# A change to a kernel

A Trainium2 kernel in raw Bass. Each change is traced through the code before it is run; then its result is given, and at the end why.

## The inputs

From the reference program:

~~~python
kernel_name = 'mk_prb_d2_jaxref_r8_19a2d9'
~~~

The reference program's inputs, by name, type and shape:

~~~text
L0_attn_x: float32 [8, 512, 128]
L0_attn_w_in: float32 [384, 128]
L0_attn_b_in: float32 [384]
L0_attn_w_out: float32 [128, 128]
L0_attn_b_out: float32 [128]
L0_ffn_weight_q: int8 [128, 128]
L0_ffn_weight_scale: float32 [128]
L0_ffn_bias: float32 [128]
L1_attn_Wk: float32 [128, 128]
L1_attn_bk: float32 [128]
L1_attn_Wq: float32 [128, 128]
L1_attn_bq: float32 [128]
L1_attn_Wv: float32 [128, 128]
L1_attn_bv: float32 [128]
L1_ffn_norm_scale: float32 [128]
L1_ffn_w_router: float32 [8, 128]
L1_ffn_w_up: float32 [8, 512, 128]
L1_ffn_w_down: float32 [8, 128, 256]
~~~

## The kernel

This version passes the check below. Parts that the changes do not touch are left out, as marked.

~~~python
from contextlib import ExitStack
import concourse.bass as bass
from concourse import mybir
F32 = mybir.dt.float32
BF16 = mybir.dt.bfloat16
I32 = mybir.dt.int32
U32 = mybir.dt.uint32
ALU = mybir.AluOpType
ACT = mybir.ActivationFunctionType
AX = mybir.AxisListType
P = 128
NB = 8
T = 512
NT = T // P
# ... lines 15 to 17 left out
HP = P // 2
NS = T // HP
HG = 4
STEPS = NA // HG
# ... lines 22 to 32 left out
NA_BANKS = 3
RING = 3
# ... lines 35 to 42 left out
def layer0(nc, ctx, x, w_inT, b_in, bv, w_outT, b_out, wqT, wscale, fbias, x1_dram, buf, later):
    parts_dram = nc.dram_tensor("parts_dram", [NB, 2, 2, NTERM, HP, T], BF16).ap()
    base_dram = nc.dram_tensor("base_dram", [NB, P, NT, P], F32).ap()
    def sb(name, shape, dt=F32):
        return ctx.enter_context(nc.sbuf_tensor(name, shape, dt))
    def sem(name):
        return ctx.enter_context(nc.semaphore(name))
# ... lines 50 to 52 left out
    wq = sb("wq", [P, P], BF16)
# ... lines 54 to 61 left out
    ident = buf["ident"]
# ... lines 63 to 84 left out
    xnT = [sb(f"xnT{i}", [P, T]) for i in range(2)]
# ... lines 86 to 99 left out
    x1s, dma_x1 = buf["x1s"], buf["x1_stored"]
    A = [ctx.enter_context(nc.psum_tensor(f"A{i}", [P, 512], F32)) for i in range(NA_BANKS)]
    SB = [ctx.enter_context(nc.psum_tensor(f"SB{i}", [P, 512], F32)) for i in range(NB_BANKS)]
    PV = ctx.enter_context(nc.psum_tensor("PV", [P, 512], F32))
    misc = ctx.enter_context(nc.psum_tensor("misc", [P, 512], F32))
# ... lines 105 to 108 left out
    dve_const dve_bn dve_ag dve_amax dve_xs dve_xr dve_ffn dve_max dve_mp dve_bv dve_rec dve_ctx dve_x1
    act_bq act_xnT act_xqT act_qf act_q1 act_kf act_k1 act_exp act_v act_pv act_mT act_ctxT
    pe_xnT pe_q pe_k pe_xqT pe_ffn pe_v pe_A pe_B pe_PV pe_mT pe_ctx pe_ctxT pe_out pe_bv""".split()
    s = {n: sem(n) for n in names}
    (dma_w, dma_rows, dma_x, dma_base_r, dma_base_w, dma_pq, dma_pk, dma_stack, dma_m, dma_later, pool_later,
     pool_const, dve_fill, pool_rs, pool_ve, pool_xn, pool_t1, pool_t2, pool_xq, pool_b0, pool_b1, pool_b2,
     pool_rq, pool_q2, pool_q3, pool_rk, pool_k2, pool_k3,
     dve_const, dve_bn, dve_ag, dve_amax, dve_xs, dve_xr, dve_ffn, dve_max, dve_mp, dve_bv, dve_rec, dve_ctx, dve_x1,
     act_bq, act_xnT, act_xqT, act_qf, act_q1, act_kf, act_k1, act_exp, act_v, act_pv, act_mT, act_ctxT,
     pe_xnT, pe_q, pe_k, pe_xqT, pe_ffn, pe_v, pe_A, pe_B, pe_PV, pe_mT, pe_ctx, pe_ctxT, pe_out, pe_bv) = (
# ... lines 119 to 124 left out
    block = ctx.enter_context(nc.Block())
    @block.sync
    def _(sp):
# ... lines 128 to 133 left out
        def store_parts(g, which):
            tile, runs, done, ready = ((qp, QRUNS, dma_pq, pool_q3), (kp, KRUNS, dma_pk, pool_k3))[which]
            sp.wait_ge(ready, g + 1)
            for par in range(2):
                for n, count, part, width in runs:
                    src = tile[HP * par:HP * par + HP, part:part + width, :]
                    if width < count:
                        src = src.to_broadcast([HP, count, T])
                    sp.dma_start(parts_dram[g, which, par, n:n + count].rearrange("n r t -> r n t"), src)\
                        .then_inc(done, 16)
        def load(g):
            pg = g % RING
            if g >= RING:
                sp.wait_ge(pe_B, SLOTS * (g - RING + 1))
            for which, tile, stored in ((0, Qs, dma_pq), (1, Ks, dma_pk)):
                sp.wait_ge(stored, PARTS * (g + 1))
                for par in range(2):
                    r0 = HP * par
                    sp.dma_start(tile[pg][r0:r0 + MROW].rearrange("r a t -> r (a t)"),
                                 parts_dram[g, which, par].rearrange("n (d a) t -> (n d) (a t)", a=NA))\
                        .then_inc(dma_stack, 16)
        def place_max(step):
            hg, pg = step % STEPS, step // STEPS % RING
# ... lines 157 to 159 left out
            for par in range(2):
                r0 = HP * par + MROW
                sp.dma_start(Qs[pg][r0:r0 + 2, HG * hg:HG * hg + HG, :].rearrange("r a (s q) -> r (a s) q", q=HP),
# ... lines 163 to 170 left out
        for row, src in ((ws_row, wscale), (bo_row, b_out), (fb_row, fbias)):
            sp.dma_start(row[:], src.partition_broadcast(P)).then_inc(dma_rows, 16)
# ... lines 173 to 193 left out
            place_max(STEPS * b + 1)
            if b > 0:
                sp.wait_ge(dve_x1, b)
                sp.dma_start(x1v[b - 1], x1s[:]).then_inc(dma_x1, 16)
            if g + 1 < NB:
                load_x(g + 1)
            if g < NB:
                store_parts(g, 0)
                store_parts(g, 1)
            if b + 1 < NB:
                place_max(STEPS * b + 2)
            if g < NB:
                load(g)
                sp.wait_ge(pool_b2, g + 1)
                sp.dma_start(base_dram[g], base2[:]).then_inc(dma_base_w, 16)
        sp.wait_ge(dma_x1, 16 * 2)
# ... lines 210 to 216 stand in the diff
        sp.wait_ge(dve_x1, NB)
        sp.dma_start(x1v[NB - 1], x1s[:]).then_inc(dma_x1, 16)
        sp.wait_ge(dma_later, 16 * (2 + len(later)))
    @block.gpsimd
    def _(pool):
        pool.memset(ident[:], 0.0).then_inc(pool_const, 1)
        pool.memset(mhalf[:], -0.5).then_inc(pool_const, 1)
        pool.memset(ident16[:], 0.0).then_inc(pool_const, 1)
        pool.memset(band[:], 0.0).then_inc(pool_const, 1)
        pool.wait_ge(pool_const, 4)
        for m in (ident, ident16):
            pool.affine_select(out=m[:], in_=m[:], compare_op=ALU.not_equal, fill=1.0, base=0,
                               pattern=[[-1, P]], channel_multiplier=1).then_inc(pool_const, 1)
        for half in range(2):
            pool.wait_ge(pool_const, 6 + 2 * half)
            near = band[HP * half:HP * half + HP, 0:HP]
# ... lines 233 to 238 left out
        def rstd_of(g):
            pool.wait_ge(dve_ag, NT * (g + 1))
            pool.tensor_scalar(veps[:], mv[:, :, 1], 1e-5, None, ALU.add).then_inc(pool_ve, 1)
            pool.wait_ge(pool_ve, g + 1)
            pool.tensor_tensor(rstd[:], veps[:], mhalf[:], ALU.pow).then_inc(pool_rs, 1)
        def norm(g):
            pool.wait_ge(pool_rs, g + 1)
            if g > 0:
                pool.wait_ge(pe_xnT, g)
# ... lines 248 to 250 left out
            for i in range(NT):
                pool.tensor_scalar(xn[:, i, :], xb[:, i, :], mv[:, i, 0:1], rstd[:, i:i + 1],
                                   ALU.subtract, ALU.mult).then_inc(pool_xn, 1)
        def base_x(g):
# ... lines 255 to 257 left out
            pool.tensor_tensor(base0[:], xb[:], xn[:], ALU.add).then_inc(pool_b0, 1)
        def quant_scale(g):
# ... lines 260 to 262 left out
            for i in range(NT):
                pool.tensor_scalar(t1[:, i, :], xn[:, i, :], xrec[:, i:i + 1], MAGIC, ALU.mult, ALU.add)\
# ... lines 265 to 275 left out
        def base_bias(g):
# ... lines 277 to 279 left out
            pool.tensor_tensor(base1[:], base0[:], bsum_row[:].unsqueeze(1).to_broadcast([P, NT, P]), ALU.add)\
                .then_inc(pool_b1, 1)
        def base_ffn(g):
# ... lines 283 to 286 left out
            pool.tensor_tensor(base2[:], base1[:], ffn[:], ALU.add).then_inc(pool_b2, 1)
# ... lines 288 to 313 left out
        pool.wait_ge(dve_const, 2)
# ... lines 315 to 339 left out
        for dst, value in ((buf["tri"], 1.0), (buf["ones"], 1.0), (buf["mhalf"], -0.5)):
            pool.memset(dst[:], value).then_inc(pool_later, 1)
        pool.wait_ge(pool_later, 3)
        pool.affine_select(out=buf["tri"][:], in_=buf["tri"][:], compare_op=ALU.is_gt, fill=0.0, base=0,
                           pattern=[[1, P]], channel_multiplier=-1).then_inc(pool_later, 1)
    @block.scalar
    def _(act):
        act.wait_ge(dma_w, 32)
        SC = float(HD) ** -0.5
        act.activation(bq_col[:], b_col[:, 0:1], ACT.Copy, scale=SC).then_inc(act_bq, 1)
        def evac_xnT(g):
            act.wait_ge(pe_xnT, g + 1)
            act.activation(xnT[g % 2][:], misc[:], ACT.Copy).then_inc(act_xnT, 1)
        def evac_q(g):
            act.wait_ge(pe_q, g + 1)
# ... lines 355 to 363 left out
        def evac_k(g):
            act.wait_ge(pe_k, g + 1)
# ... lines 366 to 372 left out
        def evac_xqT(g):
            act.wait_ge(pe_xqT, g + 1)
            act.activation(xqT[:], misc16, ACT.Copy).then_inc(act_xqT, 1)
        def evac_mT(step):
# ... lines 377 to 379 left out
            act.activation(mT[:, step % 2, :], misc16[0:2 * UNITS, 0:P], ACT.Copy).then_inc(act_mT, 1)
# ... lines 381 to 388 left out
        def evac_pv(step):
# ... lines 390 to 392 left out
            act.activation(cs[:, step % STEPS, :], PV[:], ACT.Copy).then_inc(act_pv, 1)
        def evac_v(g, odd, par):
            act.wait_ge(pe_v, g + 1)
            if g < 2:
                act.wait_ge(dve_const, 8)
# ... lines 398 to 403 left out
            act.activation(out, vals[rows, :, par], ACT.Copy).then_inc(act_v, 1)
        def evac_ctxT(g):
            act.wait_ge(pe_ctxT, g + 1)
            act.activation(ctxT[:], misc[:], ACT.Copy).then_inc(act_ctxT, 1)
# ... lines 408 to 451 left out
    def _(dve):
# ... lines 453 to 462 left out
        def scales(g):
# ... lines 464 to 466 left out
            nc.vector.tensor_scalar(xscale[:], amax[:], 1e-6, 1.0 / 127.0, ALU.max, ALU.mult).then_inc(dve_xs, 1)
            dve.wait_ge(dve_xs, g + 1)
            nc.vector.reciprocal(xrec[:], xscale[:]).then_inc(dve_xr, 1)
        def ffn_out(g, i):
# ... lines 471 to 475 left out
            nc.vector.scalar_tensor_tensor(ffn[:, i, :], misc[:, i * P:(i + 1) * P], xscale[:, i:i + 1],
                                           ws_row[:], ALU.mult, ALU.mult).then_inc(dve_ffn, 1)
        def maxima(step, n):
# ... lines 479 to 484 left out
            nc.vector.tensor_tensor_reduce(scores_of, scores_of, band[:, skip:skip + w], -1.0, 3e38, ALU.add, ALU.min,
                                           mneg[:, step % 2, col:col + 1]).then_inc(dve_max, 1)
        def max_parts(step):
# ... lines 488 to 492 left out
            nc.vector.tensor_reduce(upper, mneg[:, par, :].unsqueeze(2), AX.X, ALU.max).then_inc(dve_mp, 1)
            dve.wait_ge(dve_mp, 2 * step + 1)
            nc.vector.tensor_tensor(lower, mneg[:, par, :], upper, ALU.subtract).then_inc(dve_mp, 1)
        def context(g, half, bank):
# ... lines 497 to 503 left out
            nc.vector.tensor_tensor(ctxn[:, 2 * half:2 * half + 2, :].rearrange("p q (h d) -> p (q h) d", d=HD),
                                    v[:, :, 0:HD], rec[:, half, :].unsqueeze(2).to_broadcast([P, 2 * H, HD]),
                                    ALU.mult).then_inc(dve_ctx, 1)
        def out_x1(g):
            dve.wait_ge(pe_out, g + 1)
# ... lines 509 to 511 left out
            nc.vector.tensor_tensor(x1s[:].rearrange("p i d -> p (i d)"), misc[:],
                                    base_r[:].rearrange("p i d -> p (i d)"), ALU.add).then_inc(dve_x1, 1)
# ... lines 514 to 523 left out
        nc.vector.tensor_copy(wq[:], wq8[:].bitcast(mybir.dt.int8)).then_inc(dve_const, 1)
        nc.vector.tensor_copy(bv_wide[:], bv_col[:].to_broadcast([P, P])).then_inc(dve_bv, 1)
        nc.vector.tensor_tensor(fb_row[:], bo_row[:], fb_row[:], ALU.add).then_inc(dve_bv, 1)
        dve.wait_ge(dve_bv, 2)
        dve.wait_ge(pe_bv, 1)
        nc.vector.tensor_tensor(bsum_row[:], PV[:, 0:P], fb_row[:], ALU.add).then_inc(dve_const, 1)
        dve.wait_ge(pool_const, 10)
        nc.vector.tensor_copy(ends16[:, 0, :], band[:, 0:HP]).then_inc(dve_const, 1)
        nc.vector.tensor_copy(ends16[:, 1, :], band[:, 4 * HP:5 * HP]).then_inc(dve_const, 1)
# ... lines 533 to 537 left out
        for i in range(2):
            nc.vector.memset(Va[i][:], 0.0).then_inc(dve_const, 1)
        dve.wait_ge(dve_const, 6)
        for par in range(2):
            rows, col = slice(HP * par, HP * par + HP), 2 * HD * par + HD
            for i in range(2):
                nc.vector.memset(Va[i][rows, :, :, col:col + 1], 1.0).then_inc(dve_const, 1)
# ... lines 545 to 587 left out
    def _(pe):
        def turn_xn(g, before):
            pe.wait_ge(pool_xn, NT * (g + 1))
            pe.wait_ge(*before)
            for i in range(NT):
                mm = nc.tensor.transpose(misc[:, i * P:(i + 1) * P], xn[:, i, :], ident[:])
            mm.then_inc(pe_xnT, 1)
        def project(g, which, done, before):
            pe.wait_ge(act_xnT, g + 1)
            pe.wait_ge(*before)
            nc.tensor.matmul(misc[:], w_in[:, which * P:(which + 1) * P], xnT[g % 2][:], start=True, stop=True)\
                .then_inc(done, 1)
        def values(g, before):
            pe.wait_ge(act_xnT, g + 1)
            pe.wait_ge(*before)
            for i in range(NT):
                mm = nc.tensor.matmul(misc[:, i * P:(i + 1) * P], xnT[g % 2][:, i * P:(i + 1) * P],
                                      w_in[:, 2 * P:3 * P], start=True, stop=True)
            mm.then_inc(pe_v, 1)
        def turn_xq(g, before):
            pe.wait_ge(pool_xq, g + 1)
            pe.wait_ge(*before)
            for i in range(NT):
                mm = nc.tensor.transpose(misc16[:, i * P:(i + 1) * P], xq[:, i, :], ident16[:])
            mm.then_inc(pe_xqT, 1)
        def ffn_mm(g, before):
            pe.wait_ge(act_xqT, g + 1)
            pe.wait_ge(*before)
            for i in range(NT):
                mm = nc.tensor.matmul(misc[:, i * P:(i + 1) * P], xqT[:, i * P:(i + 1) * P], wq[:],
                                      start=True, stop=True)
            mm.then_inc(pe_ffn, 1)
        def piece(step, n):
# ... lines 621 to 628 left out
            for r0 in (0, HP):
                rows = slice(r0, r0 + MROW)
                mm = nc.tensor.matmul(A[k % NA_BANKS][r0:r0 + HP, 0:w], Qs[b % RING][rows, a, HP * sub:HP * sub + HP],
                                      Ks[b % RING][rows, a, lo:lo + w], start=True, stop=True)
            mm.then_inc(pe_A, 1)
# ... lines 634 to 637 left out
        def scores(b, u):
# ... lines 639 to 651 left out
            for r0 in (0, HP):
# ... lines 653 to 658 left out
                mm = nc.tensor.matmul(ends, ident16[rows, rows], masks, start=False, stop=True, skip_group_check=True)
            mm.then_inc(pe_B, 1)
        def attend(step, sub):
# ... lines 662 to 667 left out
            for c in range(HG):
                mm = nc.tensor.matmul(PV[32 * c:32 * c + 32, lo:lo + w], Va[b % 2][:, sub, HG * hg + c, :],
                                      Pb[:, group % 4, c, 0:w], start=sub == 0, stop=True, skip_group_check=True,
                                      tile_position=(0, 32 * c))
            mm.then_inc(pe_PV, 1)
        def turn_ctx(g, half, bank, before):
            pe.wait_ge(act_pv, STEPS * (g + 1))
            pe.wait_ge(*before)
            for q in range(2):
                for hg in range(STEPS):
                    k, qb = 2 * q + hg, 2 * half + q
                    mm = nc.tensor.transpose(bank[:, k * P:(k + 1) * P], cs[:, hg, qb * P:(qb + 1) * P], ident[:])
            mm.then_inc(pe_ctx, 1)
        def turn_ctxn(g, before):
            pe.wait_ge(dve_ctx, 2 * (g + 1))
            pe.wait_ge(*before)
            for qb in range(NT):
                mm = nc.tensor.transpose(misc[:, qb * P:(qb + 1) * P], ctxn[:, qb, :], ident[:])
            mm.then_inc(pe_ctxT, 1)
        def out_mm(g):
            pe.wait_ge(act_ctxT, g + 1)
            for i in range(NT):
                mm = nc.tensor.matmul(misc[:, i * P:(i + 1) * P], ctxT[:, i * P:(i + 1) * P], w_out[:],
                                      start=True, stop=True)
            mm.then_inc(pe_out, 1)
# ... lines 693 to 698 left out
        project(0, 0, pe_q, (act_xnT, 1))
        project(0, 1, pe_k, (act_q1, 1))
        turn_xn(1, (act_k1, 1))
        project(1, 0, pe_q, (act_xnT, 2))
        project(1, 1, pe_k, (act_q1, 2))
        turn_xq(0, (act_k1, 2))
        pe.wait_ge(dve_const, 4)
# ... lines 706 to 716 left out
        for b in range(NB):
            g = b + 2
            for u in range(SLOTS):
# ... lines 720 to 738 left out
                if g < NB:
                    if u == 33:
                        turn_xn(g, (dve_x1, b) if b > 0 else (act_mT, 2))
                    if u == 37:
                        project(g, 0, pe_q, (act_xnT, g + 1))
                    if u == 43:
                        project(g, 1, pe_k, (act_q1, g + 1))
# ... lines 746 to 751 left out
                    for group in (first, first + 1):
                        if group >= 0:
                            attend(group // NS, group % NS)
        for sub in (NS - 2, NS - 1):
            attend(NSTEP - 1, sub)
        turn_ctx(NB - 1, 0, misc, (dve_x1, NB - 1))
        turn_ctx(NB - 1, 1, A[0], (dve_max, UNITS * NSTEP))
        turn_ctxn(NB - 1, (dve_ctx, 2 * NB))
        out_mm(NB - 1)
NE = 8
HID = 256
TOPK = 2
TOKENS = NB * T
ROW = P + 2
CAP = TOKENS + P
NTILES = -(-(TOKENS * TOPK + NE * (P - 1)) // P // 8) * 8
# ... lines 768 to 774 stand in the diff
    buf["tri"] = sb("tri", [P, P], BF16)
    buf["ones"] = sb("ones", [P, P], BF16)
    buf["mhalf"] = sb("mhalf", [P, NT])
    buf["xb"] = [sb(f"xb{i}", [P, NT, P]) for i in range(2)]
    buf["x1s"] = sb("x1s", [P, NT, P])
    buf["x1_stored"] = ctx.enter_context(nc.semaphore("x1_stored"))
    return buf
def layer1(nc, ctx, x1, buf, xs, x2b, tab, w_up, w_dn, w_up_in, w_dn_in):
    def sb(name, shape, dt=F32):
# ... lines 784 to 794 stand in the diff
    dest_i = sb("dest_i", [P, NT * TOPK], I32)
    dest = sb("dest", [P, NT * TOPK])
    tile_i = sb("tile_i", [1, NTILES], I32)
    tile_f = sb("tile_f", [1, NTILES])
    nine_i = sb("nine_i", [1, NE + 1], I32)
    nine_f = sb("nine_f", [1, NE + 1])
    upto = sb("upto", [1, NE, NE])
    padrow = sb("padrow", [P, ROW])
    stats = sb("l1_stats", [P, NT, 6])
    mv = sb("l1_mv", [P, NT, 2])
    arg = sb("l1_arg", [P, 2, NT])
    inv = [sb(f"l1_inv{i}", [P, 2, NT]) for i in range(2)]
    mhalves = sb("l1_mhalves", [P, 2, NT])
    xn = [sb(f"l1_xn{i}", [P, NT, P]) for i in range(2)]
    junk = sb("l1_junk", [P, NT, P])
    ssq = sb("l1_ssq", [P, NT])
    base = [sb(f"l1_base{i}", [P, NT, P]) for i in range(2)]
    xnT = sb("l1_xnT", [P, T])
# ... lines 813 to 820 left out
    sc = sb("sc", [P, NT, NE])
# ... lines 822 to 830 left out
    M = [sb(f"M{i}", [P, NT, NE], BF16) for i in range(2)]
    S = [sb(f"S{i}", [P, NE], BF16) for i in range(2)]
    msum = sb("msum", [P, NE])
    Re = sb("Re", [P, NT, NE])
    prod = sb("prod", [P, NT, TOPK, NE])
    posf = sb("posf", [P, NT, TOPK])
    pos = [sb(f"pos{i}", [P, NT, TOPK], U32) for i in range(2)]
    pay = [sb(f"pay{i}", [P, TOPK, NT, ROW]) for i in range(2)]
    cnt = sb("cnt", [P, NE])
    padp = sb("padp", [1, NE])
    padi = sb("padi", [1, NE], I32)
    nt_a = sb("nt_a", [P, NE])
    nt_f = sb("nt_f", [P, NE])
    cprod = sb("cprod", [1, NE, NE])
    cum = sb("cum", [1, NE])
    vals = sb("vals", [1, NE + 1])
    cx = sb("cx", [1, NE])
    le = sb("le", [1, NTILES, NE])
    et = sb("et", [1, NTILES])
    oh9 = sb("oh9", [1, NTILES, NE + 1])
    pv9 = sb("pv9", [1, NTILES, NE + 1])
# ... lines 852 to 865 stand in the diff
    act_pay1, act_pay2, act_up, act_sq, act_xnT, act_q, act_k, act_exp, act_em, act_bqs = (
# ... lines 867 to 874 stand in the diff
    RB = 11
    ISC = float(P) ** -0.5
    def batches(eng, body):
        body(0, 0, False, 0)
        with eng.Fori(0, (NB - 2) // 2) as i:
            body(2 * i + 1, 1, False, i + 1)
            body(2 * i + 2, 0, False, i + 1)
        body(NB - 1, 1, True, 0)
    block = ctx.enter_context(nc.Block())
    @block.sync
    def _(sp):
        def wait(sem, value):
            sp.wait_ge(sem, value)
            if not isinstance(value, int):
                sp.sem_inc(sp_passed)
        xv = x1.rearrange("b (p i) d -> b p i d", i=NT)
        wait(buf["x1_stored"], 16 * NB)
        sp.dma_start(w_up[:], w_up_in).then_inc(dma_up, 16)
        sp.dma_start(w_dn[:], w_dn_in).then_inc(dma_dn, 16)
        wait(dve_const, 2)
        sp.dma_start(xs[NE * CAP:NE * CAP + P, :], padrow[:]).then_inc(dma_pad_hw, 16)
        def body(g, p, last, prior):
            if not last:
                wait(pool_base, g + 1)
                if not (isinstance(g, int) and g == 0):
# ... lines 900 to 910 left out
    def _(pool):
        def wait(sem, value):
            pool.wait_ge(sem, value)
            if not isinstance(value, int):
                pool.sem_inc(pool_passed)
        def root_0():
            wait(dve_ag, NT)
            pool.tensor_scalar(arg[:, 0, :], mv[:, :, 1], 1e-5, None, ALU.add).then_inc(pool_ve, 1)
            wait(pool_ve, 1)
            pool.tensor_tensor(inv[1][:, 0, :], arg[:, 0, :], mhalf[:], ALU.pow).then_inc(pool_inv, 1)
        def roots(g, pg):
            wait(act_sq, NT * (g + 1))
            pool.tensor_scalar(arg[:, 1, :], ssq[:], 1.0 / P, 1e-6, ALU.mult, ALU.add).then_inc(pool_me, 1)
            wait(dve_ag, NT * (g + 2))
            pool.tensor_scalar(arg[:, 0, :], mv[:, :, 1], 1e-5, None, ALU.add).then_inc(pool_ve, 1)
            wait(pool_me, g + 1)
            wait(pool_ve, g + 2)
            pool.tensor_tensor(inv[pg][:], arg[:], mhalves[:], ALU.pow).then_inc(pool_inv, 1)
        def base_of(g, pg):
            wait(dve_xn, NT * (g + 1))
            if not (isinstance(g, int) and g < 2):
                wait(dve_out, g - 1)
            pool.tensor_tensor(base[pg][:], xb[pg][:], xn[pg][:], ALU.add).then_inc(pool_base, 1)
        def scatter(g, p):
            wait(dve_rb, RB * (g + 1))
# ... lines 936 to 950 left out
        def body(g, p, last, prior):
            if not last:
                roots(g + 1, 1 - p)
                base_of(g + 1, 1 - p)
            scatter(g, p)
        batches(pool, body)
        for rows in dma_rows:
            wait(rows, 16 * TOPK * NT * NB // 2)
    @block.scalar
    def _(act):
        act.activation(bqs[:], bqc[:], ACT.Copy, scale=ISC).then_inc(act_bqs, 1)
        def squares(g, pg):
            act.wait_ge(pool_inv, g + 1)
            for i in range(NT):
                act.wait_ge(dve_xn, NT * g + i + 1)
# ... lines 966 to 972 stand in the diff
        def evac_k(g, pg):
            act.wait_ge(pe_k, g + 1)
            act.activation(kT[pg][:], QK[:], ACT.Identity, bias=bkc[:, 0:1]).then_inc(act_k, 1)
        def gate_exp(g):
            act.wait_ge(dve_ra, RA * (g + 1))
            act.wait_ge(dve_rb, RB * g)
            act.activation(em[:], dm[:], ACT.Exp).then_inc(act_em, 1)
        def rows_of(g, pg, before):
            act.wait_ge(dma_rows[pg], 16 * TOPK * NT * before)
            act.wait_ge(pool_inv, g + 2)
            for i in range(NT):
                act.activation(pay[pg][:, 0, i, 0:P], xn[pg][:, i, :], ACT.Copy, scale=inv[pg][:, 1, i:i + 1])\
                    .then_inc(act_pay1, 1)
            act.wait_ge(act_pay1, NT * (g + 1))
            act.activation(pay[pg][:, 1, :, 0:P], pay[pg][:, 0, :, 0:P], ACT.Copy).then_inc(act_pay2, 1)
        def scale_up(g):
            act.wait_ge(dma_up, 16)
            w = w_up[:, bass.ds(g, 1), :].rearrange("p a d -> p (a d)")
            act.activation(w, w, ACT.Copy, scale=nsc[:, 0:1]).then_inc(act_up, 1)
# ... lines 992 to 998 left out
        def body(g, p, last, prior):
            if not last:
                evac_xnT(g + 1)
            for kt in range(NT):
                act.wait_ge(dve_max, NT * g + kt + 1)
                act.wait_ge(pe_out, g)
# ... lines 1005 to 1017 left out
    def _(dve):
        def stat(g, pg):
            if not (isinstance(g, int) and g < 2):
                dve.wait_ge(dma_x, 16 * (g - 1))
            if not (isinstance(g, int) and g == 0):
                dve.wait_ge(pool_ve, g)
            for i in range(NT):
                nc.vector.bn_stats(stats[:, i, :], xb[pg][:, i, :]).then_inc(dve_bn, 1)
            for i in range(NT):
                dve.wait_ge(dve_bn, NT * g + i + 1)
                if not isinstance(g, int):
                    dve.sem_inc(dve_passed)
                nc.vector.bn_aggr(mv[:, i, :], stats[:, i, :]).then_inc(dve_ag, 1)
        def norm_of(g, pg):
            dve.wait_ge(pool_inv, g + 1)
            if not (isinstance(g, int) and g < 2):
                dve.wait_ge(act_pay2, g - 1)
            for i in range(NT):
                nc.vector.tensor_scalar(xn[pg][:, i, :], xb[pg][:, i, :], mv[:, i, 0:1], inv[1 - pg][:, 0, i:i + 1],
# ... lines 1037 to 1044 stand in the diff
                ins.then_inc(dve_ra, 1)
                done[0] = done[0] + 1
                if wait:
# ... lines 1048 to 1057 stand in the diff
                step(nc.vector.max_index(ix[:, i, :], mx[:, i, :], sc[:, i, :]), i == NT - 1)
            step(nc.vector.tensor_copy(ixf[:], ix[:]))
            step(nc.vector.tensor_tensor(oh[pg][:], iota8[:].unsqueeze(1).unsqueeze(1).to_broadcast([P, NT, TOPK, NE]),
                                         ixf[:, :, 0:TOPK].unsqueeze(3).to_broadcast([P, NT, TOPK, NE]), ALU.is_equal))
            step(nc.vector.tensor_tensor(M[pg][:], oh[pg][:, :, 0, :], oh[pg][:, :, 1, :], ALU.add), False)
            step(nc.vector.tensor_tensor(dm[:], mx[:, :, 1], mx[:, :, 0], ALU.subtract))
        def ranks(g, last):
            dve.wait_ge(pe_rank, g + 1)
            if last:
# ... lines 1067 to 1073 stand in the diff
            def step(ins, wait=True):
                ins.then_inc(dve_rb, 1)
                done[0] = done[0] + 1
                if wait:
                    dve.wait_ge(dve_rb, done[0])
            dve.wait_ge(act_pay2, g + 1)
            done[0] = done[0] + 1
            dve.wait_ge(dve_rb, done[0])
            step(nc.vector.tensor_tensor(prod[:], oh[p][:], Re[:].unsqueeze(2).to_broadcast([P, NT, TOPK, NE]),
                                         ALU.mult))
            step(nc.vector.tensor_reduce(posf[:], prod[:], AX.X, ALU.add))
            step(nc.vector.tensor_copy(pos[p][:], posf[:]), False)
            step(nc.vector.tensor_reduce(msum[:], M[p][:].rearrange("p i e -> p e i"), AX.X, ALU.add))
            step(nc.vector.tensor_tensor(S[1 - p][:], S[p][:], msum[:], ALU.add), False)
            step(nc.vector.tensor_scalar(dest[:], dest[:], float(TOPK * NT), None, ALU.add))
            dve.wait_ge(act_em, g + 1)
            step(nc.vector.tensor_scalar(den[:], em[:], 1.0, None, ALU.add))
            step(nc.vector.tensor_copy(
                pay[p][:, :, :, P + 1].bitcast(I32).rearrange("p k i -> p i k"),
                dest[:].rearrange("p (i k) -> p i k", k=TOPK)))
            step(nc.vector.reciprocal(pay[p][:, 0, :, P], den[:]))
            step(nc.vector.tensor_tensor(pay[p][:, 1, :, P], em[:], pay[p][:, 0, :, P], ALU.mult), False)
        stat(0, 0)
# ... lines 1097 to 1103 stand in the diff
        nc.vector.tensor_copy(iota8[:], iota8i[:]).then_inc(dve_const, 1)
        nc.vector.tensor_scalar(ebase[:], iota8i[:], float(CAP), None, ALU.mult).then_inc(dve_const, 1)
        nc.vector.tensor_scalar(dest[:], dest_i[:], -float(TOPK * NT), None, ALU.add).then_inc(dve_const, 1)
        nc.vector.tensor_copy(tile_f[:], tile_i[:]).then_inc(dve_const, 1)
        nc.vector.tensor_copy(nine_f[:], nine_i[:]).then_inc(dve_const, 1)
        nc.vector.memset(S[0][:], 0.0).then_inc(dve_const, 1)
        dve.wait_ge(dve_const, 9)
        nc.vector.tensor_tensor(upto[:], iota8[0:1, :].unsqueeze(1).to_broadcast([1, NE, NE]),
                                iota8[0:1, :].unsqueeze(2).to_broadcast([1, NE, NE]), ALU.is_le).then_inc(dve_const, 1)
        evac_v(0, 0)
        norm_of(1, 1)
        dve.wait_ge(dve_const, 10)
        route_a(0, 0)
        fin = [0]
        def step(ins, wait=True):
            ins.then_inc(dve_fin, 1)
            fin[0] += 1
            if wait:
# ... lines 1122 to 1128 stand in the diff
            o = 1 - p
            if last:
                ranks(g, last)
                rows_to_pad()
            for kt in range(NT):
                dve.wait_ge(pe_S, NT * g + kt + 1)
                dve.wait_ge(act_exp, NT * g)
                nc.vector.tensor_reduce(mneg[:, kt:kt + 1], Sb[kt][:], AX.X, ALU.max, negate=True)\
                    .then_inc(dve_max, 1)
            if not last:
                ranks(g, last)
                stat(g + 2, p)
            for kt in range(NT):
                dve.wait_ge(act_exp, NT * g + kt + 1)
                dve.wait_ge(pe_out, g)
                nc.vector.reciprocal(srec[:, kt:kt + 1], ssum[:, kt:kt + 1]).then_inc(dve_rec, 1)
                dve.wait_ge(dve_rec, NT * g + kt + 1)
                dve.wait_ge(dve_v, g + 1)
                nc.vector.tensor_scalar(vs[:, kt, :], v[p][:, kt, :], srec[:, kt:kt + 1], ISC, ALU.mult, ALU.mult)\
# ... lines 1148 to 1153 left out
            dve.wait_ge(pe_out, g + 1)
            dve.wait_ge(pool_base, g + 1)
            nc.vector.tensor_tensor(x2b[:, bass.ds(g * NT, NT), :], OU[:].rearrange("p (i d) -> p i d", i=NT),
                                    base[p][:], ALU.add).then_inc(dve_out, 1)
        batches(dve, body)
        step(nc.vector.tensor_scalar(nt_a[:], cnt[:], 1.0 / P, (P - 1) / P - (P - 1) / (2 * P), ALU.mult, ALU.add))
        step(nc.vector.tensor_scalar(nt_f[:], nt_a[:], MAGIC, MAGIC, ALU.add, ALU.subtract))
        step(nc.vector.tensor_tensor(cprod[:], upto[:], nt_f[0:1, :].unsqueeze(1).to_broadcast([1, NE, NE]), ALU.mult))
        step(nc.vector.tensor_reduce(cum[:], cprod[:], AX.X, ALU.add))
        step(nc.vector.tensor_tensor(cx[:], cum[:], nt_f[0:1, :], ALU.subtract))
        step(nc.vector.scalar_tensor_tensor(vals[:, 0:NE], cx[:], -float(P), ebase[0:1, :], ALU.mult, ALU.add), False)
        step(nc.vector.memset(vals[:, NE:NE + 1], float(NE * CAP)))
        step(nc.vector.tensor_tensor(le[:], cum[:].unsqueeze(1).to_broadcast([1, NTILES, NE]),
                                     tile_f[:].unsqueeze(2).to_broadcast([1, NTILES, NE]), ALU.is_le))
        step(nc.vector.tensor_reduce(et[:], le[:], AX.X, ALU.add))
        step(nc.vector.tensor_tensor(oh9[:], nine_f[:].unsqueeze(1).to_broadcast([1, NTILES, NE + 1]),
                                     et[:].unsqueeze(2).to_broadcast([1, NTILES, NE + 1]), ALU.is_equal))
        step(nc.vector.tensor_tensor(pv9[:], oh9[:], vals[:].unsqueeze(1).to_broadcast([1, NTILES, NE + 1]), ALU.mult))
        step(nc.vector.tensor_reduce(bt[:], pv9[:], AX.X, ALU.add))
        step(nc.vector.scalar_tensor_tensor(bt2[:], tile_f[:], float(P), bt[:], ALU.mult, ALU.add))
        step(nc.vector.tensor_scalar(tab[:, 0, :], bt2[:], float(NE * CAP), None, ALU.min), False)
        step(nc.vector.tensor_scalar(tab[:, 1, :], et[:], float(NE - 1), None, ALU.min))
    @block.tensor
    def _(pe):
# ... lines 1178 to 1183 stand in the diff
        def rank(g, p, last):
# ... lines 1185 to 1199 stand in the diff
        def q(g):
            pe.wait_ge(act_xnT, g + 1)
            pe.wait_ge(act_k, g)
            nc.tensor.matmul(QK[:], wq[:], xnT[:], start=True, stop=True).then_inc(pe_q, 1)
        def k(g):
# ... lines 1205 to 1227 stand in the diff
                rank(g, p, last)
            else:
                turn(g + 1, o)
            pe.wait_ge(act_k, g + 1)
            pe.wait_ge(act_exp, NT * g)
            for kt in range(NT):
                nc.tensor.matmul(Sb[kt][:], kT[p][:, kt * P:(kt + 1) * P], qT[p][:], start=True, stop=True)\
                    .then_inc(pe_S, 1)
            if not last:
                rank(g, p, last)
# ... lines 1238 to 1244 stand in the diff
            for i in range(NT):
                for kt in range(NT):
                    mm = nc.tensor.matmul(OU[:, i * P:(i + 1) * P], pr[:, kt, i * P:(i + 1) * P], vs[:, kt, :],
                                          start=kt == 0, stop=kt == NT - 1)
            mm.then_inc(pe_out, 1)
        batches(pe, body)
def experts(nc, ctx, xs, yk, w_up, w_dn, tab, ident):
    def sb(name, shape, dt=F32):
        return ctx.enter_context(nc.sbuf_tensor(name, shape, dt))
    def sem(name):
        return ctx.enter_context(nc.semaphore(name))
    R = 8
    xt = [sb(f"xt{i}", [P, ROW]) for i in range(R)]
    xT = [sb(f"xT{i}", [P, P]) for i in range(2)]
    sg = [sb(f"sg{i}", [P, HID]) for i in range(2)]
    h = [sb(f"h{i}", [P, HID]) for i in range(2)]
    hT = [sb(f"hT{i}", [P, HID]) for i in range(2)]
    y = [sb(f"y{i}", [P, P]) for i in range(R)]
    XT = [ctx.enter_context(nc.psum_tensor(f"XT{i}", [P, 512], F32)) for i in range(2)]
    UP = [ctx.enter_context(nc.psum_tensor(f"UP{i}", [P, 512], F32)) for i in range(2)]
    HT = [ctx.enter_context(nc.psum_tensor(f"HT{i}", [P, 512], F32)) for i in range(2)]
    DN = [ctx.enter_context(nc.psum_tensor(f"DN{i}", [P, 512], F32)) for i in range(2)]
    act_table, act_xT, act_silu, act_y, dve_h, dve_hT, pe_xT, pe_up, pe_hT, pe_dn = (
        sem("ex_" + n) for n in "table xT silu yo h hT pxT pup phT pdn".split())
# ... lines 1269 to 1276 left out
    def lag(t0, t, n):
        return not isinstance(t0, int) or t0 + t >= n
    def more(t0, r):
        return not isinstance(t0, int) or t0 + r + 1 < NTILES
    block = ctx.enter_context(nc.Block())
    @block.sync
    def _(sp):
        def wait(sem, value):
            sp.wait_ge(sem, value)
            if not isinstance(value, int):
# ... lines 1287 to 1297 left out
    def _(pool):
        def wait(sem, value):
            pool.wait_ge(sem, value)
            if not isinstance(value, int):
# ... lines 1302 to 1313 left out
    def _(act):
        def evac_xT(t, r):
            act.wait_ge(pe_xT, t + 1)
            act.activation(xT[r % 2][:], XT[r % 2][:, 0:P], ACT.Copy).then_inc(act_xT, 1)
        def evac_y(t, r):
            act.wait_ge(pe_dn, t + 1)
            act.activation(y[r][:], DN[r % 2][:, 0:P], ACT.Copy).then_inc(act_y, 1)
# ... lines 1321 to 1340 left out
    def _(dve):
# ... lines 1342 to 1344 left out
        def body(t0, i):
            for r in range(R):
# ... lines 1347 to 1350 left out
                nc.vector.scalar_tensor_tensor(h[r % 2][:], sg[r % 2][:], xt[r][:, P:P + 1], UP[r % 2][:, 0:HID],
                                               ALU.mult, ALU.mult).then_inc(dve_h, 1)
# ... lines 1353 to 1355 left out
    def _(pe):
# ... lines 1357 to 1361 left out
        def turn_h(t, r, some):
# ... lines 1363 to 1365 left out
            for j in range(2):
                mm = nc.tensor.transpose(HT[r % 2][:, j * P:(j + 1) * P], h[r % 2][:, j * P:(j + 1) * P], ident[:])
            mm.then_inc(pe_hT, 1)
        def down(t, r, some, e):
# ... lines 1370 to 1372 left out
            for j in range(2):
                mm = nc.tensor.matmul(DN[r % 2][:, 0:P], hT[r % 2][:, j * P:(j + 1) * P],
                                      w_dn[:, bass.ds(e * 2 + j, 1), :].rearrange("p a d -> p (a d)"),
                                      start=j == 0, stop=j == 1)
            mm.then_inc(pe_dn, 1)
# ... lines 1378 to 1408 left out
def combine(nc, ctx, yk, x2b, out):
    yb = ctx.enter_context(nc.sbuf_tensor("yb", [P, NB, NT, TOPK, P], F32))
    ysum = ctx.enter_context(nc.sbuf_tensor("ysum", [P, NB, NT, P], F32))
    res = ctx.enter_context(nc.sbuf_tensor("res", [P, NB, NT, P], F32))
    loaded = [ctx.enter_context(nc.semaphore(f"cb_load{b}")) for b in range(NB)]
    added, done, stored = (ctx.enter_context(nc.semaphore("cb_" + n)) for n in ("added", "done", "stored"))
    yv = yk.rearrange("(p b i k) d -> b p (i k d)", p=P, b=NB, i=NT)
    ov = out.rearrange("b (p i) d -> b p (i d)", i=NT)
    block = ctx.enter_context(nc.Block())
# ... lines 1418 to 1422 left out
    def _(dve):
        for b in range(NB):
            dve.wait_ge(loaded[b], 16)
            nc.vector.tensor_tensor(ysum[:, b], yb[:, b, :, 0, :], yb[:, b, :, 1, :], ALU.add).then_inc(added, 1)
            dve.wait_ge(added, b + 1)
            nc.vector.tensor_tensor(res[:, b], ysum[:, b], x2b[:, b * NT:(b + 1) * NT, :], ALU.add).then_inc(done, 1)
    @block.scalar
    def _(act):
        for b in range(NB):
            act.wait_ge(done, b + 1)
            act.dma_start(ov[b], res[:, b].rearrange("p i d -> p (i d)")).then_inc(stored, 16)
        act.wait_ge(stored, 16 * NB)
def build(nc, x, w_inT, b_in, bv0, w_outT, b_out, wqT, wscale, fbias, WqT, bq, WkT, bk, WvT, bv, nscale, wrT,
          w_up_in, w_dn_in, out):
    x1 = nc.dram_tensor("x1_dram", [NB, T, P], F32).ap()
    xs = nc.dram_tensor("expert_rows", [NE * CAP + P, ROW], F32).ap()
    yk = nc.dram_tensor("results", [TOKENS * TOPK, P], F32).ap()
    with ExitStack() as outer:
        def sb(name, shape, dt=F32):
# ... lines 1442 to 1448 stand in the diff
            layer0(nc, ctx, x, w_inT, b_in, bv0, w_outT, b_out, wqT, wscale, fbias, x1, buf, later)
        x2b = sb("x2b", [P, NB * NT, P])
        tab = sb("tab", [1, 2, NTILES], I32)
        w_up = sb("w_up", [P, NE, 2 * HID])
        w_dn = sb("w_dn", [P, NE * 2, P])
        with ExitStack() as ctx:
            layer1(nc, ctx, x1, buf, xs, x2b, tab, w_up, w_dn, w_up_in, w_dn_in)
        with ExitStack() as ctx:
            experts(nc, ctx, xs, yk, w_up, w_dn, tab, buf["ident"])
        with ExitStack() as ctx:
            combine(nc, ctx, yk, x2b, out)
def by_parity(w):
    import numpy as np
    parts = w.reshape((3, H // 2, 2, HD) + w.shape[1:])
    qk = np.moveaxis(parts[:2], 1, 3).reshape((2 * P,) + w.shape[1:])
    v = np.moveaxis(parts[2], 0, 1).reshape((P,) + w.shape[1:])
    return np.concatenate([qk, v])
def kernel(**inputs):
# ... lines 1467 to 1470 left out
    arrays = {
# ... lines 1472 to 1474 left out
        "WqT": a["L1_attn_Wq"].T, "bq": a["L1_attn_bq"], "WkT": a["L1_attn_Wk"].T, "bk": a["L1_attn_bk"],
        "WvT": a["L1_attn_Wv"].T, "bv": a["L1_attn_bv"],
        "nscale": a["L1_ffn_norm_scale"], "wrT": a["L1_ffn_w_router"].T,
# ... lines 1478 to 1488 left out
~~~

## The check

Each version is built for the chip and then run in the instruction-level simulator with its race detector on. The run must end, and the outputs must be finite and agree with the reference within bounds. A version can fail by a data race, a semaphore race, a deadlock, NaN or inf, wrong values, a read of memory that it has not written, or a refusal by the build. The simulator fills memory that was never written with NaN and refuses most reads of bytes that still belong to an earlier tile. The race detector takes semaphore waits and drains, with what follows from them, as order. Queue order serves between TensorE's matmuls and transposes, except in the row-tile case below; on another engine it does not order a compute instruction's write after an earlier compute instruction's read, whatever the distance. It also counts as data races, when nothing orders them, two engines on one PSUM bank and 32-partition quadrant, reads included; two matmuls from different row tiles of one tiling mode into one bank and quadrant; and two Pool instructions in which different Q7 cores both read or both write the same 16 partitions, the cores being counted from each operand's start partition. A wait on an engine's compute instruction covers its earlier compute instructions. Most reads of SBUF or PSUM bytes last written under another tensor's name are refused, padding included.

## Change 1, to the kernel above

~~~diff
--- before.py
+++ after.py
@@ -210,7 +210,7 @@
         for i in range(2):
             sp.dma_start(buf["xb"][i][:], x1_dram[i].rearrange("(p i) d -> p i d", i=NT)).then_inc(dma_later, 16)
         for dst, src in later:
-            sp.dma_start(dst[:], src).then_inc(dma_later, 16)
+            sp.dma_start(dst[:] if dst is not buf["wvr"] else dst[:, 0:P], src).then_inc(dma_later, 16)
         sp.wait_ge(dve_x1, NB - 1)
         sp.wait_ge(dma_base_w, 16 * NB)
         sp.dma_start(base_r[:], base_dram[NB - 1]).then_inc(dma_base_r, 16)
@@ -768,7 +768,8 @@
 def layer1_inputs(nc, ctx):
     def sb(name, shape, dt=F32):
         return ctx.enter_context(nc.sbuf_tensor("l1_" + name, shape, dt))
-    buf = {n: sb(n, [P, P]) for n in ("wq", "wk", "wv", "bvr")}
+    buf = {n: sb(n, [P, P]) for n in ("wq", "wk", "bvr")}
+    buf["wvr"] = sb("wvr", [P, P + NE])
     buf.update({n: sb(n, [P, 1]) for n in ("bqc", "bkc", "nsc")})
     buf["wr"] = sb("wr", [P, NE])
     buf["ident"] = sb("ident", [P, P])
@@ -784,11 +785,10 @@
         return ctx.enter_context(nc.sbuf_tensor(name, shape, dt))
     def sem(name):
         return ctx.enter_context(nc.semaphore(name))
-    wq, wk, wv, bvr, bqc, bkc, nsc, wr = (
-        buf[n] for n in ("wq", "wk", "wv", "bvr", "bqc", "bkc", "nsc", "wr"))
+    wq, wk, wvr, bvr, bqc, bkc, nsc, wr = (
+        buf[n] for n in ("wq", "wk", "wvr", "bvr", "bqc", "bkc", "nsc", "wr"))
     ident, tri, ones, mhalf, xb = (buf[n] for n in ("ident", "tri", "ones", "mhalf", "xb"))
     bqs = sb("l1_bqs", [P, 1])
-    wrs = sb("l1_wrs", [P, NE])
     iota8i = sb("iota8i", [P, NE], I32)
     iota8 = sb("iota8", [P, NE])
     ebase = sb("ebase", [P, NE])
@@ -852,14 +852,15 @@
     bt = sb("bt", [1, NTILES])
     bt2 = sb("bt2", [1, NTILES])
     Sb = [ctx.enter_context(nc.psum_tensor(f"l1_S{i}", [P, 512], F32)) for i in range(NT)]
-    XV = ctx.enter_context(nc.psum_tensor("l1_XV", [P, 512], F32))
+    XR = ctx.enter_context(nc.psum_tensor("l1_XR", [P, 1024], F32))
+    XV, RT = XR[:, 0:512], XR[:, 512 + 2 * (P + NE):1024]
+    blocks = XR[:].rearrange("p (b w) -> p b w", b=2)[:, :, 0:2 * (P + NE)].rearrange("p b (i w) -> p b i w", i=2)
     QK = ctx.enter_context(nc.psum_tensor("l1_QK", [P, 512], F32))
-    RT = ctx.enter_context(nc.psum_tensor("l1_RT", [P, 512], F32))
     OU = ctx.enter_context(nc.psum_tensor("l1_OU", [P, 512], F32))
     sp_passed, pool_passed, dve_passed = (sem("l1s_passed_" + n) for n in ("sp", "pool", "dve"))
     names = """x pad_hw const cdve ve rms_e inv base pay1 pay2 up sq xnT qT kT exp em bqs
         bn ag xn max v rec vs out ra rb fin
-        p_xnT p_q p_k p_v p_r p_rank p_S p_out p_cnt sc_dma pad_dma""".split()
+        p_xnT p_q p_k p_v p_rank p_S p_out p_cnt sc_dma pad_dma""".split()
     s = {n: sem("l1s_" + n) for n in names}
     dma_x, dma_pad_hw, dma_up, dma_dn = s["x"], s["pad_hw"], sem("l1s_w_up"), sem("l1s_w_dn")
     pool_const, pool_ve, pool_me, pool_inv, pool_base = (s[n] for n in "const ve rms_e inv base".split())
@@ -867,8 +868,8 @@
         s[n] for n in "pay1 pay2 up sq xnT qT kT exp em bqs".split())
     dve_const, dve_bn, dve_ag, dve_xn, dve_max, dve_v, dve_rec, dve_vs, dve_out, dve_ra, dve_rb, dve_fin = (
         s[n] for n in "cdve bn ag xn max v rec vs out ra rb fin".split())
-    pe_xnT, pe_q, pe_k, pe_v, pe_r, pe_rank, pe_S, pe_out, pe_cnt = (
-        s[n] for n in "p_xnT p_q p_k p_v p_r p_rank p_S p_out p_cnt".split())
+    pe_xnT, pe_q, pe_k, pe_v, pe_rank, pe_S, pe_out, pe_cnt = (
+        s[n] for n in "p_xnT p_q p_k p_v p_rank p_S p_out p_cnt".split())
     dma_rows, dma_pads = [sem(f"l1s_rows{i}") for i in range(2)], s["pad_dma"]
     NCP = 5
     RA = 13
@@ -966,7 +967,7 @@
                 act.activation(junk[:, i, :], xn[pg][:, i, :], ACT.Square, accum_out=ssq[:, i:i + 1]).then_inc(act_sq, 1)
         def evac_xnT(g):
             act.wait_ge(pe_xnT, g + 1)
-            act.activation(xnT[:], XV[:], ACT.Copy).then_inc(act_xnT, 1)
+            act.activation(xnT[:], XV, ACT.Copy).then_inc(act_xnT, 1)
         def evac_q(g, pg):
             act.wait_ge(pe_q, g + 1)
             act.activation(qT[pg][:], QK[:], ACT.Identity, bias=bqs[:, 0:1], scale=ISC).then_inc(act_q, 1)
@@ -1037,8 +1038,9 @@
                                         ALU.subtract, ALU.mult).then_inc(dve_xn, 1)
         def evac_v(g, pg):
             dve.wait_ge(pe_v, g + 1)
-            nc.vector.tensor_tensor(v[pg][:], XV[:].rearrange("p (i d) -> p i d", i=NT),
-                                    bvr[:].unsqueeze(1).to_broadcast([P, NT, P]), ALU.add).then_inc(dve_v, 1)
+            nc.vector.tensor_tensor(v[pg][:].rearrange("p (b i) d -> p b i d", b=2), blocks[:, :, :, 0:P],
+                                    bvr[:].unsqueeze(1).unsqueeze(1).to_broadcast([P, 2, 2, P]), ALU.add)\
+                .then_inc(dve_v, 1)
         def route_a(g, pg):
             done = [RA * g]
             def step(ins, wait=True):
@@ -1048,10 +1050,11 @@
                     dve.wait_ge(dve_ra, done[0])
                     if not isinstance(g, int):
                         dve.sem_inc(dve_passed)
-            dve.wait_ge(pe_r, g + 1)
+            dve.wait_ge(pe_v, g + 1)
             dve.wait_ge(act_em, g)
-            step(nc.vector.tensor_tensor(sc[:], RT[:, 0:NT * NE].rearrange("p (i e) -> p i e", e=NE),
-                                         inv[pg][:, 1, :].unsqueeze(2).to_broadcast([P, NT, NE]), ALU.mult))
+            step(nc.vector.tensor_tensor(sc[:].rearrange("p (b i) e -> p b i e", b=2), blocks[:, :, :, P:P + NE],
+                                         inv[pg][:, 1, :].rearrange("p (b i) -> p b i", b=2).unsqueeze(3)
+                                         .to_broadcast([P, 2, 2, NE]), ALU.mult))
             for i in range(NT):
                 step(nc.vector.max(mx[:, i, :], sc[:, i, :]), i == NT - 1)
             for i in range(NT):
@@ -1067,7 +1070,7 @@
                 dve.wait_ge(pe_cnt, 1)
             if not (isinstance(g, int) and g == 0):
                 dve.wait_ge(dve_rb, RB * g)
-            nc.vector.tensor_tensor(Re[:], RT[:, 64:64 + NT * NE].rearrange("p (i e) -> p i e", e=NE),
+            nc.vector.tensor_tensor(Re[:], RT[:, 0:NT * NE].rearrange("p (i e) -> p i e", e=NE),
                                     ebase[:].unsqueeze(1).to_broadcast([P, NT, NE]), ALU.add).then_inc(dve_rb, 1)
         def route_b(g, p):
             done = [RB * g]
@@ -1097,7 +1100,7 @@
         nc.vector.memset(padrow[:], 0.0).then_inc(dve_const, 1)
         dve.wait_ge(dve_const, 1)
         nc.vector.memset(padrow[:, P + 1:P + 2].bitcast(I32), TOKENS * TOPK).then_inc(dve_const, 1)
-        nc.vector.tensor_scalar(wrs[:], wr[:], nsc[:, 0:1], None, ALU.mult).then_inc(dve_const, 1)
+        nc.vector.tensor_scalar(wvr[:, P:P + NE], wr[:], nsc[:, 0:1], None, ALU.mult).then_inc(dve_const, 1)
         norm_of(0, 0)
         stat(1, 1)
         dve.wait_ge(pool_const, NCP)
@@ -1122,7 +1125,7 @@
                 dve.wait_ge(dve_fin, fin[0])
         def rows_to_pad():
             dve.wait_ge(pe_cnt, 1)
-            step(nc.vector.tensor_copy(cnt[:], RT[:, 128:128 + NE]))
+            step(nc.vector.tensor_copy(cnt[:], RT[:, 64:64 + NE]))
             step(nc.vector.tensor_tensor(padp[:], cnt[0:1, :], ebase[0:1, :], ALU.add))
             step(nc.vector.tensor_copy(padi[:], padp[:]), False)
         def body(g, p, last, prior):
@@ -1178,6 +1181,8 @@
         def turn(g, pg):
             pe.wait_ge(dve_xn, NT * (g + 1))
             pe.wait_ge(dve_v, g)
+            if not (isinstance(g, int) and g == 0):
+                pe.wait_ge(dve_ra, RA * (g - 1) + 1)
             for i in range(NT):
                 mm = nc.tensor.transpose(XV[:, i * P:(i + 1) * P], xn[pg][:, i, :], ident[:])
             mm.then_inc(pe_xnT, 1)
@@ -1185,15 +1190,17 @@
             pe.wait_ge(dve_ra, RA * (g + 1))
             if not (isinstance(g, int) and g == 0):
                 pe.wait_ge(dve_rb, RB * g)
-            for i in range(NT):
-                out = RT[:, 64 + i * NE:64 + (i + 1) * NE]
-                nc.tensor.matmul(out, tri[:], M[p][:, i, :], start=True, stop=False)
-                for j in range(i):
-                    nc.tensor.matmul(out, ones[:], M[p][:, j, :], start=False, stop=False)
-                mm = nc.tensor.matmul(out, ones[:], S[p][:], start=False, stop=True)
+            out = RT[:, 0:NT * NE]
+            nc.tensor.matmul(out, tri[:], M[p][:].rearrange("p i e -> p (i e)"), start=True, stop=True)
+            for j in range(NT - 1):
+                nc.tensor.matmul(out[:, (j + 1) * NE:], ones[:], M[p][:, j, :].unsqueeze(1)
+                                 .to_broadcast([P, NT - 1 - j, NE]), start=False, stop=True,
+                                 skip_group_check=True)
+            mm = nc.tensor.matmul(out, ones[:], S[p][:].unsqueeze(1).to_broadcast([P, NT, NE]), start=False, stop=True,
+                                  skip_group_check=True)
             mm.then_inc(pe_rank, 1)
             if last:
-                out = RT[:, 128:128 + NE]
+                out = RT[:, 64:64 + NE]
                 for j in range(NT):
                     nc.tensor.matmul(out, ones[:], M[p][:, j, :], start=j == 0, stop=False)
                 nc.tensor.matmul(out, ones[:], S[p][:], start=False, stop=True).then_inc(pe_cnt, 1)
@@ -1205,23 +1212,17 @@
             pe.wait_ge(act_q, g + 1)
             nc.tensor.matmul(QK[:], wk[:], xnT[:], start=True, stop=True).then_inc(pe_k, 1)
         def values(g):
-            for i in range(NT):
-                mm = nc.tensor.matmul(XV[:, i * P:(i + 1) * P], xnT[:, i * P:(i + 1) * P], wv[:],
+            if not (isinstance(g, int) and g == 0):
+                pe.wait_ge(dve_rb, RB * (g - 1) + 1)
+            for i in range(NT):
+                mm = nc.tensor.matmul(blocks[:, i // 2, i % 2, :], xnT[:, i * P:(i + 1) * P], wvr[:],
                                       start=True, stop=True)
             mm.then_inc(pe_v, 1)
-        def router(g):
-            if not (isinstance(g, int) and g == 0):
-                pe.wait_ge(dve_rb, RB * (g - 1) + 1)
-            for i in range(NT):
-                mm = nc.tensor.matmul(RT[:, i * NE:(i + 1) * NE], xnT[:, i * P:(i + 1) * P], wrs[:],
-                                      start=True, stop=True)
-            mm.then_inc(pe_r, 1)
         turn(0, 0)
         q(0)
+        pe.wait_ge(dve_const, 3)
         values(0)
         k(0)
-        pe.wait_ge(dve_const, 3)
-        router(0)
         def body(g, p, last, prior):
             o = 1 - p
             if last:
@@ -1238,7 +1239,6 @@
             if not last:
                 q(g + 1)
                 values(g + 1)
-                router(g + 1)
                 k(g + 1)
             pe.wait_ge(dve_vs, NT * (g + 1))
             pe.wait_ge(dve_out, g)
@@ -1442,7 +1442,8 @@
             return outer.enter_context(nc.sbuf_tensor(name, shape, dt))
         buf = layer1_inputs(nc, outer)
         column = {"bqc": bq, "bkc": bk, "nsc": nscale}
-        later = [(buf[n], src) for n, src in (("wq", WqT), ("wk", WkT), ("wv", WvT), ("wr", wrT))]
+        later = [(buf[n], src) for n, src in (("wq", WqT), ("wk", WkT), ("wr", wrT))]
+        later += [(buf["wvr"], WvT)]
         later += [(buf[n], column[n].rearrange("(p a) -> p a", a=1)) for n in column]
         later += [(buf[n], src.partition_broadcast(P)) for n, src in (("bvr", bv),)]
         with ExitStack() as ctx:
~~~

### Trace

Step 1. Hunks in order.
- layer0's SP: the `later` loop writes `dst[:, 0:P]` for `buf["wvr"]`.
- `layer1_inputs`: `wv` [P,128] becomes `wvr` [P,136].
- layer1 head: `wv` and `wrs` go, `wvr` comes.
- PSUM: `XV` and `RT` (one bank each) become `XR` [P,1024], with views `XV`, `RT`, `blocks`.
- Semaphore `pe_r` removed.
- ACT: `evac_xnT` reads the view `XV`.
- DVE: `evac_v` and the first step of `route_a` read `blocks`; the latter waits on `pe_v`.
- DVE: ranks now at `RT` 0:32, count at 64:72; `wvr[:, P:P+NE]` is written in place of `wrs`.
- PE: `turn` gains a `dve_ra` wait; `rank` is refolded; `values` and `router` merge; the prologue and the body are reordered.
- build: the `later` list.

Step 2. DMA count. `later` had wq, wk, wv, wr, three columns and bvr: 8. Now wq, wk, wr, wvr, three and one: 8. The closing wait `16 * (2 + len(later))` follows the list anyway. The identity test meets the very object put in the list, because `buf` is passed to `layer0`. Destination [128,128] with row 136 matches WvT.

Step 3. Who writes wvr before its first read? Columns 0:128 come from the DMA, waited on at layer0's end. Columns 128:136 come from the DVE `tensor_scalar(wvr[:, P:P + NE], wr[:], nsc...)`, the third `dve_const` increment (padrow memset 1, its bitcast memset 2). PE has `pe.wait_ge(dve_const, 3)` ahead of `values(0)`. A value of 3 also covers the earlier DVE instructions. Could this wait block? DVE reaches that line before `norm_of(0, 0)`, and `turn(0,0)` already needs `dve_xn` from `norm_of`, so nothing circular arises. Size: 544 bytes against 512+32; the 32 bytes merely move into the outer scope.

Step 4. PSUM geometry. Banks: Sb 4, XR 2, QK 1, OU 1, in total 8. XR follows four full banks, so it starts on a bank. `blocks`: columns b*512 + i*136, width 136: 0..136, 136..272, 512..648, 648..784. `RT` is 784:1024, 240 columns; ranks use 784..816, the count 848..856. No overlap, and each matmul output stays in one 2 KiB bank. All views belong to one tensor, so names agree.

Step 5. Operand legality. `evac_v` has out [P,2,2,128], `blocks[:, :, :, 0:P]` with steps 512, 136, 1, and bvr broadcast with zero steps: three free dimensions each, as the existing `oh` instruction already has. One PSUM input. The read crosses banks; the Trainium skill's advanced-details page states that one instruction may read multiple PSUM banks on TRN2. The block order b,i equals i_total = 2b+i, matching `blocks[:, i // 2, i % 2, :]`. The `sc` step has the same layout with inv [P,2,2] expanded to 8. Values agree.

Step 6. Bank 0 hazards: does `turn(g)` overwrite router columns before they are read? `turn` writes all 512 columns. It waits `dve_v >= g` (evac_v of g-1) and `dve_ra >= RA*(g-1)+1` (the `sc` step of g-1 is its first increment). For g=1: dve_v 1, dve_ra 1; for g=4: 4 and 40; for g=7: 7 and 79. Both readers done. The ACT reader of XV for g-1 finished before `values(g-1)`, since `q(g-1)` waits `act_xnT >= g`. Then `values(g)` writes bank 0 after `q(g)` waited `act_xnT >= g+1`, so ACT is out of the bank. Closed by those lines.

Step 7. Deadlock by the new `turn` wait? In body(g), PE runs `turn(g+1)` needing the first step of route_a(g). For g=0 that is in the DVE prologue: evac_v(0), norm_of(1), route_a(0), needing pe_v 1, act_em 0, both reachable. For later g, the DVE call is in lines left out, but `rank(g)` in the same PE body needs all of route_a(g), while DVE's S maxima need the PE matmuls that follow `turn`. If route_a(g) came after DVE's maxima of g, those maxima need pe_S after `turn(g+1)`, and a cycle would form. Yet ranks(g) on DVE comes before `stat(g+2)` and needs pe_rank, which needs route_a(g); so route_a(g) must be in the previous body, beside norm_of(g+1), which `turn(g+1)` needs too. Its position within the left-out tail does not matter: that tail waits on PE work of body g-1 only, and `pe_v` for g is issued there by `values(g)`.

Step 8. Bank 1 hazards, now shared by values 2-3 and the ranks. `rank(g)` waits `dve_ra >= RA*(g+1)`; evac_v(g) is needed out of the bank too. In the prologue evac_v precedes route_a, and a wait covers earlier instructions of the engine. For middle trips the order is unprinted, but the body(g) path has `turn(g+1)` waiting `dve_v >= g+1` before `rank(g)`. For the last body no `turn` runs before `rank(7)`; there the order evac_v, route_a decides, and only the prologue prints it. Between rank and values: `values(g)` waits `dve_rb >= RB*(g-1)+1`, the Re read of g-1, e.g. g=1: 1, g=7: 67. DVE issues ranks(g-1) right after the maxima, whose matmuls precede; the wait can be met, because `rank(g-1)` precedes `values(g)` on PE. Reads of v and sc of g-1 were covered by rank(g-1)'s wait. At the end, `ranks` waits pe_cnt before reading Re when last, so the count matmuls do not meet a DVE read; nothing writes bank 1 afterwards.

Step 9. `has_written` in bank 1. The Trainium skill's PSUM page says start clears the bits of the whole bank on written quadrants, not data. Each `values` matmul stands alone. `rank` starts on 32 columns via tri, then j=0 adds M_0 to columns 8:32, j=1 M_1 to 16:32, j=2 M_2 to 24:32, then S to all. So block i gets tri·M_i + sum over j<i of ones·M_j + ones·S, as before. The tri matmul set the bits of all 32 columns, so the rest accumulate. The count group starts afterwards and clears only bits; the rank data stays. Integers in fp32: exact.

Step 10. Matmul shapes: out [P,24], moving [P,3,8] with a zero step: 24 columns either way, bf16 on both sides. The out view is 2-D and the moving 3-D; the sizes agree, and the Trainium skill does not say that ranks must match. Small residual refusal risk. `skip_group_check=True` serves the start=False parts, and the first has stop=True.

Step 11. Removed `pe_r`: its only printed waiter, route_a, moved to `pe_v`, which is incremented by the last of the four 136-column matmuls, thus after both value and router columns exist. No second incrementer.

Step 12. Weighing. No certain fault. Riskiest access is `turn` over bank 0's router columns, closed by `pe.wait_ge(dve_ra, RA * (g - 1) + 1)`; next is rank in the bank of values, closed by `dve_ra`. Remaining doubts: the 2-D/3-D matmul operand and the unprinted DVE tail. A pass is expected.

Verdict before the run: it passes the check (chance of passing: 84 in 100).

### Result

The version passed the check. It also gave the right result on a Trainium2 chip.

## Why change 1 passed

A near version failed with a data race:

~~~text
PsumBankConflict: PSUM bank conflict (core 0): DVE READ(l1_XR) and the earlier PE WRITE(l1_XR) both use PSUM bank 5, partitions 0-31, and nothing orders them: the earlier instruction is PE instruction #3901 and engine DVE is only synchronized with PE instructions through #3896.
Prior Instruction I-10360 :  PE Matmult out=[dt.float32@l1_XR_set+648:[[1024, 128], [1, 136]]] in=[dt.float32@l1_wvr_set:[[136, 128], [1, 136]], dt.float32@l1_xnT_set+384:[[512, 128], [1, 128]]] start_tensor_calc=True stop_tensor_calc=True tile_size=(128, 128) tile_position=(0, 0)  update:S[l1s_p_v]++1
[cut]
~~~

From that version to this one:

~~~diff
--- before.py
+++ after.py
@@ -1213,4 +1213,6 @@
             nc.tensor.matmul(QK[:], wk[:], xnT[:], start=True, stop=True).then_inc(pe_k, 1)
         def values(g):
+            if not (isinstance(g, int) and g == 0):
+                pe.wait_ge(dve_rb, RB * (g - 1) + 1)
             for i in range(NT):
                 mm = nc.tensor.matmul(blocks[:, i // 2, i % 2, :], xnT[:, i * P:(i + 1) * P], wvr[:],
~~~

The tightest place is the second bank of `l1_XR`. The change puts value blocks 2 and 3 there together with the rank columns `RT[:, 0:NT * NE]`, so `values(g + 1)` on PE now writes the bank that DVE reads for `Re`. In the body PE issues `rank(g, p, last)`, then `q(g + 1)`, then `values(g + 1)`; DVE starts the `Re` read once `pe_rank` arrives. The line `pe.wait_ge(dve_rb, RB * (g - 1) + 1)` holds `values(g)` until that read for trip g-1 has completed.

The near version lacks it. Its message names the PE write at +648 with `l1_xnT` at +384, which is block i=3, instruction #3901. DVE was ordered only through #3896. The five instructions after that fit one `q` matmul and four `values` matmuls, so #3896 is likely the matmul that increments `pe_rank` and the DVE read is likely the `Re` read. The columns differ, but the bank and quadrant are the same.

The rule is in the Trainium skill's PSUM page: two engines on one bank and quadrant collide whatever the addresses. In the earlier kernel `RT` was a bank of its own, `values` wrote only `XV`, and `router` carried the same wait for the `RT` bank.

The trace in hindsight. The forecast was right. Step 8 decided it: it tests rank against values in the shared bank and closes it with `dve_rb`, with 1 at g=1 and 11*6+1=67 at g=7, both correct. No step that bears on the verdict is false; only step 1 overstates that the PE body is reordered, where the diff just removes `router(g + 1)` from it. Step 12 ranks a different access first, yet names the rank and value bank second and closes that with `dve_ra`; the near run shows `dve_rb` is what the bank also needs.

Step 7 and the last trip in step 8 rest on the unprinted DVE tail. The pass settles those for the checker, and also step 10's doubt about the 2-D output with a 3-D broadcast operand; the chip run gave the right result too.

To carry over. When two PSUM tensors are packed so that one result shares a bank with another, list every engine's reads and writes of that bank and check that each later write waits for the other result's reader, or that this reader waits for the write, even where the columns are disjoint.
